# A change to a kernel

A Trainium2 kernel in raw Bass for eight cores. Each change is traced through the code before it is run; then its result is given, and at the end why.

## The inputs

From the reference program:

~~~python
kernel_name = 'mk_decoder_preln_d2_seqx_r8_5d44d4'
~~~

The reference program's inputs, by name, type and shape, before any split over the cores:

~~~text
x: float32 [128, 64, 128]
ctx_1024: float32 [128, 64, 128]
L0_attn_Wq: float32 [128, 128]
L0_attn_Wk: float32 [128, 128]
L0_attn_Wv: float32 [128, 128]
L0_attn_Wo: float32 [128, 128]
L0_xattn_igate_w: float32 [8, 384]
L0_xattn_igate_b: float32 [8]
L0_xattn_fgate_w: float32 [8, 384]
L0_xattn_fgate_b: float32 [8]
L0_xattn_ln_scale: float32 [128]
L0_ffn_gate_w: float32 [8, 128]
L0_ffn_W1: float32 [8, 192, 128]
L0_ffn_W2: float32 [8, 128, 96]
L0_ffn_Ws1: float32 [384, 128]
L0_ffn_Ws2: float32 [128, 192]
L1_attn_ln_gamma: float32 [128]
L1_attn_ln_beta: float32 [128]
L1_attn_Wq: float32 [128, 128]
L1_attn_bq: float32 [128]
L1_attn_Wk: float32 [128, 128]
L1_attn_bk: float32 [128]
L1_attn_Wv: float32 [128, 128]
L1_attn_bv: float32 [128]
L1_attn_Wo: float32 [128, 128]
L1_attn_bo: float32 [128]
L1_xattn_Wq: float32 [128, 128]
L1_xattn_bq: float32 [128]
L1_xattn_Wk: float32 [128, 128]
L1_xattn_bk: float32 [128]
L1_xattn_Wv: float32 [128, 128]
L1_xattn_bv: float32 [128]
L1_xattn_Wo: float32 [128, 128]
L1_xattn_bo: float32 [128]
L1_ffn_wg1: float32 [128, 32]
L1_ffn_bg1: float32 [32]
L1_ffn_wg2: float32 [32, 40]
L1_ffn_bg2: float32 [40]
L1_ffn_We: float32 [20, 128, 128]
L1_ffn_be: float32 [20, 128]
~~~

## The kernel

This version passes the check below. Parts that the changes do not touch are left out, as marked.

~~~python
import concourse.bass as bass
from concourse import mybir
from contextlib import ExitStack
fp32 = mybir.dt.float32
bf16 = mybir.dt.bfloat16
ALU = mybir.AluOpType
ACT = mybir.ActivationFunctionType
AX = mybir.AxisListType
CORES = 8
P = 128
SEQ = 64
BPT = P // SEQ
D = 128
LN_EPS = 1e-5
TG = 2
NB = TG * BPT
TOK = TG * P
# ... lines 18 to 22 left out
class Bank:
    def __init__(self, ap):
        self.ap, self.left = ap, None
    def claim(self, pe):
        if self.left:
            pe.wait_ge(*self.left)
class Idle:
    def __init__(self, g):
        self.zeros, self.set = g.sb("idle_zeros", [P, P], bf16), g.sem("idle_set")
    def setup_pool(self, pool):
        pool.memset(self.zeros[:, :], 0.0).then_inc(self.set, 1)
    def work(self, pe, bank, count):
# ... lines 35 to 41 stand in the diff
        self.now = None
    def use(self, act, name):
        if self.now != name:
            act.preload_act_table_set(name)
        self.now = name
class LayerNorm:
    def __init__(self, g, name, tiles, by_pool=(), twice=False):
        self.eps, self.tables, self.by_pool, self.twice = g.ln_eps, g.tables, by_pool, twice
        self.roots_of = 2 if twice else 1
        if by_pool:
            self.v, self.halves = (g.sb(f"{name}_{k}", [P, self.roots_of, TG]) for k in ("shifted", "halves"))
# ... lines 53 to 59 left out
    def setup_pool(self, pool):
        if self.by_pool:
            pool.memset(self.halves[:, :, :], -0.5).then_inc(self.halves_set, 1)
# ... lines 63 to 69 left out
    def roots(self, act, first):
        q = slice(first, first + TG)
# ... lines 72 to 81 left out
    def powers(self, pool, first, call):
        q = slice(first, first + TG)
# ... lines 84 to 91 left out
        pool.tensor_tensor(self.rstd[:, :, q], v[:, :, :], self.halves[:, :, :], ALU.pow).then_inc(self.root_step, 1)
# ... lines 93 to 102 left out
def linear_attention(g):
    HD = 8
    NH = D // HD
    KVW = D + NH
    EVERY = 2
    NORM, PROJECT, ROPE, SUMS, OUT, WEIGH, FINAL, ADD = 1, 2, 3, 4, 5, 6, 7, 8
    N = g.tiles // TG
    BY_DVE = 2
    s = Stage()
    ln = LayerNorm(g, "la_ln", g.tiles)
    wqkv, wo, rope_c, rope_s, kv_mask = (g.c[k] for k in ("la_wqkv", "la_wo", "rope_c", "rope_s", "kv_mask"))
    xn = g.sb("la_xn", [P, TG, D])
    xnT = g.sb("la_xnT", [D, TOK])
# ... lines 116 to 131 stand in the diff
     qT_done, o_done, den_step, at_done, atT_ready, atT_done, y_done, x_new) = (
        g.sem("la_" + k) for k in (
            "ones_set", "xn_done", "xnT_ready", "xnT_done", "qkv_done", "rope_ab", "rope_sum", "v_done", "qk_done",
            "kv_sum", "kvm_done", "qT_ready", "qT_done", "o_done", "den_step", "at_done", "atT_ready", "atT_done",
            "y_done", "x_new"))
    s.x_ready = lambda j: (x_new, j + 1)
    s.added = lambda j: EVERY * j + ADD
# ... lines 139 to 149 stand in the diff
                ln.wait_roots(engine, j)
                if j >= 1:
                    engine.wait_ge(xnT_ready, j)
                for k in range(TG):
                    engine.tensor_scalar(xn[:, k, :], g.x[:, TG * j + k, :], ln.mean(TG * j + k), ln.scale(TG * j + k),
                                         ALU.subtract, ALU.mult).then_inc(xn_done, 1)
    def pe(pe, t):
        for j in group(t, PROJECT):
            if j == 1:
                g.idle.work(pe, qkv_b[0], 6)
            pe.wait_ge(xnT_done, j + 1)
# ... lines 161 to 167 stand in the diff
            pe.wait_ge(qk_done, j + 1)
            qT_b.claim(pe)
            for k in range(TG):
# ... lines 171 to 186 stand in the diff
            y_b.claim(pe)
            for k in range(TG):
                mm = pe.matmul(y_ps[:, D * k:D * k + D], atT[:, P * k:P * k + P], wo[:, :], start=True, stop=True)
            mm.then_inc(y_done, 1)
            y_b.left = (x_new, j + 1)
        for j in group(t, NORM):
            pe.wait_ge(xn_done, TG * j + TG)
            xnT_b.claim(pe)
            for k in range(TG):
                mm = pe.transpose(xnT_ps[:, P * k:P * k + P], xn[:, k, :], g.ident[:, :])
# ... lines 197 to 203 stand in the diff
            for k in range(TG):
                for h in range(BPT):
                    r = slice(SEQ * h, SEQ * h + SEQ)
                    mm = pe.matmul(o_ps[r, k, :], qT[:, P * k + SEQ * h:P * k + SEQ * h + SEQ], kvm[:, k, h, :], start=True, stop=True)
            mm.then_inc(o_done, 1)
            o_b.left = (at_done, j + 1)
        for j in group(t, WEIGH):
            g.idle.work(pe, y_b, 4 if j == N - 1 else 0)
            pe.wait_ge(at_done, j + 1)
            y_b.claim(pe)
# ... lines 214 to 216 left out
            y_b.left = (atT_done, j + 1)
    def act(act, t):
        for j in group(t, FINAL):
# ... lines 220 to 222 left out
            act.activation(atT[:, :], y_ps, ACT.Copy).then_inc(atT_done, 1)
        for j in group(t, OUT):
# ... lines 225 to 227 left out
            act.activation(qT[:, :], qT_ps, ACT.Copy).then_inc(qT_done, 1)
        for j in group(t, SUMS):
# ... lines 230 to 232 left out
            act.activation(qk[:, :, :], ra[:, :, :], ACT.Relu).then_inc(qk_done, 1)
# ... lines 234 to 236 left out
            ln.roots(act, TG * j)
        for j in group(t, NORM):
            act.wait_ge(xnT_ready, j + 1)
            if j >= 1:
# ... lines 241 to 253 stand in the diff
            pool.wait_ge(rope_ab, 2 * j + 2)
            av = ra[:, :, :].rearrange("p t (n two) -> p (t n) two", two=2)
            bv = rb[:, :, :].rearrange("p t (n two) -> p (t n) two", two=2)
            pool.tensor_tensor(av, av, bv[:, :, ::-1], ALU.add).then_inc(rope_sum, 1)
    def dve(dve, t):
# ... lines 259 to 262 left out
        for j in group(t, WEIGH):
# ... lines 264 to 266 left out
            dve.tensor_scalar(den[:, :, :], o_ps[:, :, D:KVW], 1e-6, None, ALU.add).then_inc(den_step, 1)
# ... lines 268 to 270 left out
            dve.tensor_tensor(at[:, :, :].rearrange("p t (h e) -> p t h e", h=NH),
                              o_ps[:, :, 0:D].rearrange("p t (h e) -> p t h e", h=NH),
                              den[:, :, :].unsqueeze(3).to_broadcast([P, TG, NH, HD]), ALU.mult).then_inc(at_done, 1)
# ... lines 274 to 277 left out
        for j in group(t, ROPE):
# ... lines 279 to 283 left out
            for to, angles in ((ra, rope_c), (rb, rope_s)):
                dve.tensor_tensor(to[:, :, :], qkv_ps[:, :, 0:2 * D], angles[:, :].unsqueeze(1).to_broadcast([P, TG, 2 * D]),
                                  ALU.mult).then_inc(rope_ab, 1)
        for j in group(t, OUT):
# ... lines 288 to 290 left out
            dve.tensor_tensor(kvm[:, :, :, :], kv_ps, kv_mask[:, :].unsqueeze(1).unsqueeze(1).to_broadcast([D, TG, BPT, KVW]),
                              ALU.mult).then_inc(kvm_done, 1)
    s.pe, s.act, s.pool, s.dve, s.setup_pool = pe, act, pool, dve, setup_pool
    return s
def mlstm(g, x_ready):
    N = g.tiles // TG
    NH, HD = 8, 16
    HP = NH // 2
    VW = HD + 1
    GW = 32
# ... lines 301 to 304 left out
    EVERY = 4
    EXP, WEIGH, VALUES, LAST = 1, 1, 2, 4
# ... lines 307 to 311 left out
    causal = g.sb("ml_causal16", [P, SEQ], bf16)
# ... lines 313 to 320 left out
    ones, zeros = g.sb("ml_ones", [P, SEQ]), g.sb("ml_zeros", [P, SEQ])
    f_abs, f_min, cs, gg, cm, floor = (g.sb("ml_" + k, [P, SEQ]) for k in ("f_abs", "f_min", "cs", "gg", "cm", "floor"))
# ... lines 323 to 326 left out
    ln, ln_h = LayerNorm(g, "ml_ln", g.tiles), LayerNorm(g, "ml_lnh", TG, by_pool=[N - 1])
    row_b, out_b = g.main[0:NB], g.main[4:6]
# ... lines 329 to 331 left out
    s_all = g.main_all[:, 0:HP, 0:TOK].rearrange("p h (b t) -> p h b t", b=NB)
    e_all = g.main_all[:, 0:NB, TOK:TOK + HP * SEQ]
# ... lines 334 to 337 left out
    (consts_set, vB_set, casts_done, q_done, qT_in_ps, kT_in_ps, qT_done, kT_done, kE_done, vB_done, gates_ready, f_step,
     gate_step, argL_done, argR_done, scores_ready, exps_done, c_done, fl_ready, fl_done, pv_done, den_step, h_done, hn_done, x_new) = (
        g.sem("ml_" + k) for k in (
            "consts_set", "vB_set", "casts_done", "q_done", "qT_in_ps", "kT_in_ps", "qT_done", "kT_done", "kE_done", "vB_done",
            "gates_ready", "f_step", "gate_step", "argL_done", "argR_done", "scores_ready", "exps_done", "c_done", "fl_ready", "fl_done",
            "pv_done", "den_step", "h_done", "hn_done", "x_new"))
# ... lines 344 to 348 left out
    def prepared(t, step):
        steps = lambda j: FIRST_STEPS if j == 0 else SECOND_STEPS if j == 1 else STEPS
        return [j for j in range(N) if t == EVERY * j - steps(j)[step]]
    def group(t, lag):
        return only((t - lag) // EVERY, N) if (t - lag) % EVERY == 0 else ()
    def tile(t, lag):
        return [(j, k) for k in range(TG) for j in group(t, lag + k)]
    def setup_pool(pool):
        ln_h.setup_pool(pool)
        pool.memset(ones[:, :], 1.0).then_inc(consts_set, 1)
        pool.memset(zeros[:, :], 0.0).then_inc(consts_set, 1)
# ... lines 360 to 365 left out
    def pool(pool, t):
        if t == EVERY * (N - 1) + LAST + 1:
            ln_h.powers(pool, 0, N - 1)
        for j in prepared(t, "args"):
# ... lines 370 to 372 left out
            pool.tensor_tensor(argL[:, j % 2, :, :], gg[:, :].unsqueeze(1).to_broadcast([P, 2, SEQ]),
                               m_par[:, :].unsqueeze(2).to_broadcast([P, 2, SEQ]), ALU.mult).then_inc(argL_done, 1)
            pool.wait_ge(gate_step, j * 6 + 5)
            pool.tensor_tensor(argR[:, j % 2, :, :], cm[:, :].unsqueeze(1).to_broadcast([P, HP, SEQ]),
                               m_hp[:, :].unsqueeze(2).to_broadcast([P, HP, SEQ]), ALU.mult).then_inc(argR_done, 1)
            pool.wait_ge(argR_done, j + 1)
        for j in prepared(t, "masks"):
# ... lines 380 to 384 left out
            for h2 in range(2):
                pool.tensor_tensor(kE[:, j % 2, :, h2, :], by_row(kT[:, :]), m_h2[:, h2:h2 + 1].unsqueeze(2).to_broadcast([D, NB, SEQ]),
                                   ALU.mult).then_inc(kE_done, 1)
            pool.wait_ge(kE_done, 2 * j + 2)
        for j in prepared(t, "values"):
# ... lines 390 to 392 left out
            if j >= 2:
                pool.wait_ge(pv_done, TG * (j - 1))
            for h2 in range(2):
                r = slice(SEQ * h2, SEQ * h2 + SEQ)
# ... lines 397 to 400 left out
    def act(act, t):
# ... lines 402 to 425 left out
        for j in prepared(t, "q_copy"):
# ... lines 427 to 429 left out
            act.activation(qT[:, j % 2, :], qT_ps, ACT.Copy).then_inc(qT_done, 1)
        for j in prepared(t, "k_copy"):
# ... lines 432 to 435 left out
            act.activation(kT[:, :], kT_ps, ACT.Copy).then_inc(kT_done, 1)
# ... lines 437 to 441 left out
    def pe(pe, t):
        for j in group(t, 0):
# ... lines 444 to 458 left out
            for b in range(NB):
                r = slice(GW * b, GW * b + GW)
                pe.matmul(e_ps[b], argL[r, u, :, :], ones_hp[r, :, :], start=False, stop=False,
                          tile_position=(GW * b, 0), skip_group_check=True)
            pe.wait_ge(argR_done, j + 1)
            for b in range(NB):
                r = slice(GW * b, GW * b + GW)
                mm = pe.matmul(e_ps[b], ones_h2[r, :, :], argR[r, u, :, :], start=False, stop=True,
                               tile_position=(GW * b, 0), skip_group_check=True)
# ... lines 468 to 470 left out
        for j, k in tile(t, VALUES):
# ... lines 472 to 482 left out
            mm.then_inc(pv_done, 1)
# ... lines 484 to 495 left out
        for j in prepared(t, "gates"):
# ... lines 497 to 502 left out
            for gate, to in ((1, f_ps), (0, i_ps)):
                for b in range(NB):
                    pe.matmul(to[GW * b:GW * b + GW, :], wg[:, 0, gate, :], qT[:, j % 2, SEQ * b:SEQ * b + SEQ], start=True, stop=False,
                              tile_position=(0, GW * b), skip_group_check=True)
                for b in range(NB):
                    mm = pe.matmul(to[GW * b:GW * b + GW, :], wgc[:, gate, :], kT[:, SEQ * b:SEQ * b + SEQ], start=False, stop=True,
                                   tile_position=(0, GW * b), skip_group_check=True)
# ... lines 510 to 526 left out
    def normalise(dve, j):
        o = g.main_all[:, 4:6, 0:NH * VW].rearrange("p t (h v) -> p t h v", v=VW)
        sums = o[:, :, :, HD]
        dve.wait_ge(pv_done, TG * j + TG)
# ... lines 531 to 540 left out
        dve.tensor_tensor(h[:, j % 2, :, :].rearrange("p t (h e) -> p t h e", h=NH), o[:, :, :, 0:HD],
                          den[:, :, :].unsqueeze(3).to_broadcast([P, TG, NH, HD]), ALU.mult).then_inc(h_done, 1)
    def dve(dve, t):
        for j in group(t, WEIGH):
            dve.wait_ge(exps_done, j + 1)
            if j >= 1:
                dve.wait_ge(pv_done, TG * j)
# ... lines 548 to 563 left out
        for j in prepared(t, "stats"):
            dve.wait_ge(*x_ready(j))
            ln.statistics(dve, group_rows(g, j))
            if j == 0:
                dve.wait_ge(g.mid, 16)
                dve.tensor_copy(causal[:, :], causal32[:, :]).then_inc(casts_done, 1)
# ... lines 570 to 578 left out
        for j in prepared(t, "scans"):
# ... lines 580 to 596 left out
            dve.tensor_tensor_scan(cm[:, :], zeros[:, :], gg[:, :], -1e30, ALU.add, ALU.max).then_inc(gate_step, 1)
# ... lines 598 to 600 left out
            dve.tensor_tensor(floor[:, :], cs[:, :], cm[:, :], ALU.add).then_inc(gate_step, 1)
    s.pe, s.act, s.pool, s.dve, s.setup_pool = pe, act, pool, dve, setup_pool
    return s
def router(g, name, hidden, x_ready, warm):
    if hidden:
        ROOTS, NORM, TURN, COPY, HIDDEN, GELU, LOGITS, BEST, EXP, SECOND, WEIGHTS = 0, 1, 1, 2, 2, 3, 3, 4, 4, 5, 6
    else:
        ROOTS, NORM, TURN, COPY, LOGITS, BEST, EXP, SECOND, WEIGHTS = 1, 2, 3, 4, 5, 6, 7, 7, 8
    N, EVERY = g.tiles // TG, 4
# ... lines 610 to 612 left out
    E = 20 if hidden else 8
# ... lines 614 to 687 left out
    def act_first(act, t):
        for j in group(t, COPY):
            act.wait_ge(tr_ready, j + 1)
            act.activation(xT[:, TOK * j:TOK * j + TOK], tr_ps, ACT.Copy).then_inc(xT_done, 1)
# ... lines 692 to 724 left out
    def dve(dve, t):
# ... lines 726 to 734 left out
        for b in block(t, BEST):
            dve.wait_ge(lg_ready, b + 1)
            if hidden:
                dve.tensor_tensor(lg[:, :, :], lg_ps, bg2.unsqueeze(1).to_broadcast([P, BT, E]), ALU.add).then_inc(lg_done, 1)
# ... lines 739 to 753 left out
def silu_experts(g, router, x_ready):
    N, E, UNITS = g.tiles // TG, 8, 8
    SILU, HIDDEN, WEIGHT, WEIGH, DOWN, HB = 1, 2, 3, 4, 5, 4
# ... lines 757 to 760 left out
    UP = 3
# ... lines 762 to 768 left out
    hid = g.sb("se_hid", [P, HB, TOK])
    hw = g.sb("se_hw", [P, 2, TOK])
    yT = g.sb("se_yT", [D, TOK])
    up_b, b_b, out_b = g.main[0:UP], g.main[3:5], g.main[5]
    f0 = g.front[0]
    rw_ps = f0.ap[0:E + 1, 0:TOK]
    turn_b = lambda k: f0 if k < N - 1 else out_b
# ... lines 776 to 781 left out
    ALL = N * UNITS
# ... lines 783 to 788 left out
    def group(t, lag):
        return only((t - lag) // UNITS, N) if (t - lag) % UNITS == 0 else ()
    def act(act, t):
        for k in range(3):
            if t == CASTS[k]:
# ... lines 794 to 796 left out
                act.activation(sel[PARTS[k], :, :], sel32, ACT.Copy).then_inc(casts_done, 1)
        for k in group(t, OUT):
# ... lines 799 to 801 left out
            act.activation(yT[:, :], out_ps, ACT.Copy).then_inc(yT_done, 1)
# ... lines 803 to 808 left out
        for k in group(t, 0):
            act.wait_ge(cleared, 3)
            act.wait_ge(rwT_ready, k + 1)
            act.activation(rw[PARTS[0], k % 2, :], rw_ps, ACT.Copy).then_inc(rw_part, 1)
        for k in group(t, 1):
            act.wait_ge(rw_part, k * 4 + 2)
            act.activation(rw[PARTS[1], k % 2, :], rest[:, :], ACT.Copy).then_inc(rw_part, 1)
    def pe(pe, t):
        for n in only(t, ALL):
            k, unit = n // UNITS, n % UNITS
            bank = up_b[n % UP]
# ... lines 820 to 823 left out
            bank.claim(pe)
            for half in range(2):
                mm = pe.matmul(bank.ap[:, TOK * half:TOK * half + TOK], w1[:, half, unit, :], xT[:, TOK * k:TOK * k + TOK],
                               start=True, stop=True)
            mm.then_inc(up_ready, 1)
            bank.left = (hid_done, n + 1)
        for k in group(t, 0):
# ... lines 831 to 833 left out
            f0.claim(pe)
# ... lines 835 to 837 left out
            f0.left = (rw_part, k * 4 + 2)
        for n in only(t - WEIGHT, ALL):
            k, unit = n // UNITS, n % UNITS
            bank = b_b[n % 2]
            if n == 0:
                pe.wait_ge(casts_done, 3)
            if unit == 0:
                g.idle.work(pe, bank, 5 if k == N - 1 else 0)
                pe.wait_ge(rw_part, k * 4 + 4)
            bank.claim(pe)
            pe.matmul(bank.ap[:, 0:TOK], sel[:, unit, :], rw[:, k % 2, :], start=True, stop=True).then_inc(b_ready, 1)
            bank.left = (hw_done, n + 1)
        for n in only(t - DOWN, ALL):
            k, unit = n // UNITS, n % UNITS
            pe.wait_ge(hw_done, n + 1)
            if unit == 0:
                out_b.claim(pe)
            mm = pe.matmul(out_ps, w2[:, unit, :], hw[:, n % 2, :], start=(unit == 0), stop=(unit == UNITS - 1))
            mm.then_inc(part_done, 1)
            if unit == UNITS - 1:
                out_b.left = (yT_done, k + 1)
        for k in group(t, OUT):
            pe.wait_ge(yT_done, k + 1)
            turn_b(k).claim(pe)
# ... lines 862 to 864 left out
            turn_b(k).left = (x_new, k + 1)
    def dve(dve, t):
# ... lines 867 to 870 left out
        for n in only(t - HIDDEN, ALL):
            dve.wait_ge(silu_done, n + 1)
            if n >= HB:
                dve.wait_ge(hw_done, n - HB + 1)
            dve.tensor_tensor(hid[:, n % HB, :], up_b[n % UP].ap[:, 0:TOK], act_g[:, n % 2, :], ALU.mult).then_inc(hid_done, 1)
        for n in only(t - WEIGH, ALL):
# ... lines 877 to 880 left out
            dve.tensor_tensor(hw[:, n % 2, :], b_b[n % 2].ap[:, 0:TOK], hid[:, n % HB, :], ALU.mult).then_inc(hw_done, 1)
# ... lines 882 to 889 left out
def softmax_attentions(g, x_ready):
    G, M, HD = 4, 4, 8
    H, W = G * M, M * SEQ
    HB, VW = H // 2, HD + 1
    OWN = g.tiles // TG
    GROUPS, PAIRS, PPG = 2 * OWN, 2 * g.tiles, TG
    GH = G // 2
    HALF = GH * W
    PREP, PAUSE = 8, 3
    MAX, EXP, TURN, VALUES = 1, 2, 3, 5
    WEIGH, FINAL, ADD = 9, 10, 11
    SCALE = 1.0 / HD ** 0.5
    s = Stage()
    causal = lambda j: j < OWN
# ... lines 904 to 909 stand in the diff
    wqk = {n: v["wqk"] for n, v in W_.items()}
    m_member = W_["sa"]["cols"][:, 8:12]
    rope, cm32 = g.c["at_rope"], g.c["at_causal"]
    ln = LayerNorm(g, "at_ln", 2 * g.tiles, by_pool=(0, 1), twice=True)
    base = g.sb("at_base", [P, 2, TG])
    cm = g.sb("at_cm16", [P, SEQ], bf16)
# ... lines 916 to 919 left out
    ra = g.sb("at_ra", [D, 2, 2, TOK])
    rb = g.sb("at_rb", [D, 2, TOK])
    km = g.sb("at_km", [D, 2, NB, M, SEQ])
    VBS = 3
    vB = g.sb("at_vB", [P, VBS, NB, HB, 2 * VW])
    nm = g.sb("at_nm", [P, 2, G, M])
    prob = g.sb("at_prob", [P, 2, G, W])
    pT = g.sb("at_pT", [P, 2, 2, HALF])
# ... lines 928 to 936 stand in the diff
    (casts_done, bias_ready, ybias_done, setup_done, an_done, r_step, base_done, x_based, aT_ready, aT_done,
     qk_ready, qk_out, qk2_ready, rb_done, rope_done, v_ready, vB_done, mask_done, km_done, s_ready, nm_done, sub_done, exp_done,
     pT_ready, pT_done, pv_done, rden_done, at_done, at_turned, atT_done,
     y_ready, x_new) = (g.sem("at_" + k) for k in (
        "casts_done", "bias_ready", "ybias_done", "setup_done", "an_done", "r_step", "base_done",
        "x_based", "aT_ready", "aT_done", "qk_ready", "qk_out", "qk2_ready", "rb_done", "rope_done", "v_ready", "vB_done",
        "mask_done", "km_done", "s_ready", "nm_done", "sub_done", "exp_done", "pT_ready", "pT_done", "pv_done", "rden_done", "at_done", "at_turned",
        "atT_done", "y_ready", "x_new"))
    SET = 3
    s.x_ready = lambda j: (x_new, OWN + j + 1)
    before = lambda j: x_ready(j) if causal(j) else (x_new, j - OWN + 1)
    by_row = lambda m: m.rearrange("p (b s) -> p b s", b=NB)
# ... lines 949 to 954 stand in the diff
    other = lambda t, lag: [j for j in group(t, lag) if not causal(j)]
    def measured(t):
        return [j for j in group(t, -PREP) if j not in ln.by_pool] + [j for j in group(t, -PREP - 1) if j in ln.by_pool]
    def q_k_done(j):
        return (rope_done, 2 * j + 2) if causal(j) else (qk_out, 2 * j + 2)
    def setup_pool(pool):
# ... lines 961 to 963 left out
        for half in range(2):
            ones = vB[SEQ * half:SEQ * half + SEQ, :, :, :, VW * half + HD:VW * half + VW]
            pool.memset(ones, 1.0).then_inc(setup_done, 1)
        pool.wait_ge(setup_done, SET)
    def pool(pool, t):
# ... lines 969 to 971 left out
        for j in own(t, -1) + other(t, -2):
            pool.wait_ge(*q_k_done(j))
            if j >= 2:
                pool.wait_ge(s_ready, 2 * PPG * (j - 1))
            for m in range(M // 2, M):
                pool.tensor_tensor(km[:, j % 2, :, m, :], by_row(ra[:, j % 2, 1, :]),
                                   m_member[:, m:m + 1].unsqueeze(2).to_broadcast([D, NB, SEQ]), ALU.mult).then_inc(mask_done, 1)
        for j in own(t, -2):
            for k in range(2):
                pool.wait_ge(rb_done, 2 * j + 1 + k)
                pool.tensor_tensor(ra[:, j % 2, k, :], ra[:, j % 2, k, :], rb[:, k, :], ALU.add).then_inc(rope_done, 1)
        for j in group(t, -5):
            if j == 0:
                pool.wait_ge(ybias_done, 2)
            pool.wait_ge(*((base_done, TG * j + TG) if causal(j) else (an_done, TG * j + TG)))
            rows = g.x[:, TG * local(j):TG * local(j) + TG, :]
            pool.tensor_tensor(rows, ybias[:, 0 if causal(j) else 1, :].unsqueeze(1).to_broadcast([P, TG, D]), rows,
                               ALU.add).then_inc(x_based, 1)
    def values_by_member(act, j):
# ... lines 991 to 993 left out
        if j >= VBS:
            act.wait_ge(pv_done, 2 * PPG * (j - VBS + 1))
        v = (f1 if causal(j) else f0).ap[:, 0:TOK]
        for h in range(BPT):
            src = v[SEQ * h:SEQ * h + SEQ, :].rearrange("p (t n two e) -> p t n two e", t=TG, two=2, e=HD)
            for half in range(2):
                dst = vB[SEQ * half:SEQ * half + SEQ, j % VBS, :, :, VW * half:VW * half + HD].rearrange("p (t h) n e -> p t h n e", h=BPT)
                op = act.activation(dst[:, :, h, :, :], src[:, :, :, half, :], ACT.Copy)
        op.then_inc(vB_done, 1)
    def act(act, t):
        for j in group(t, FINAL):
# ... lines 1005 to 1007 left out
            act.activation(atT[:, :], y_ps, ACT.Copy).then_inc(atT_done, 1)
        for j in own(t, 0):
            values_by_member(act, j)
        for j in other(t, -3):
            act.wait_ge(qk_ready, j + 1)
            act.wait_ge(s_ready, 2 * PPG * (j - 1))
            for k in range(2):
                act.activation(ra[:, j % 2, k, :], f1.ap[:, TOK * k:TOK * k + TOK], ACT.Identity,
                               bias=W_["xa"]["cols"][:, k:k + 1]).then_inc(qk_out, 1)
        for k, half in halves(t, EXP):
            g.tables.use(act, Tables.EXP_LN)
            act.wait_ge(sub_done, 2 * k + half + 1)
            p = prob[:, k % 2, GH * half:GH * half + GH, :]
            act.activation(p, p, ACT.Exp, scale=SCALE).then_inc(exp_done, 1)
        for k, half in halves(t, TURN):
            act.wait_ge(pT_ready, 2 * k + half + 1)
            if k >= 2:
                act.wait_ge(pv_done, 2 * (k - 2) + half + 1)
            act.activation(pT[:, k % 2, half, :], pT_b.ap, ACT.Copy).then_inc(pT_done, 1)
        for j in group(t, -5):
# ... lines 1028 to 1030 left out
            if causal(j):
                cols = W_["sa"]["cols"]
                act.activation(acT[:, 0, :], f0.ap[:, 0:TOK], ACT.Identity, bias=cols[:, 6:7], scale=cols[:, 5:6]).then_inc(aT_done, 1)
            else:
                act.activation(acT[:, :, :], f0.ap.rearrange("p (k n) -> p k n", k=2), ACT.Copy).then_inc(aT_done, 1)
        for j in own(t, -1) + other(t, -2):
            act.wait_ge(*q_k_done(j))
            if j >= 2:
                act.wait_ge(s_ready, 2 * PPG * (j - 1))
            for m in range(M // 2):
                op = act.activation(km[:, j % 2, :, m, :], by_row(ra[:, j % 2, 1, :]), ACT.Copy, scale=m_member[:, m:m + 1])
# ... lines 1042 to 1047 left out
    def pe(pe, t):
        if t == -PREP - 1:
            pe.wait_ge(casts_done, 3)
            f1.claim(pe)
# ... lines 1052 to 1054 left out
            f1.left = (ybias_done, 2)
        for k, half in halves(t, TURN):
            g.idle.work(pe, pT_b, 1)
            pe.wait_ge(exp_done, 2 * k + half + 1)
            pT_b.claim(pe)
            for c in range(4):
                gr, pr = GH * half + c // 2, c % 2
# ... lines 1062 to 1088 stand in the diff
            f0.claim(pe)
            for k in range(TG):
                mm = pe.transpose(f0.ap[:, P * k:P * k + P], an[:, k, :], g.ident[:, :])
            if not causal(j):
                if j == OWN:
# ... lines 1094 to 1097 left out
            f0.left = (aT_done, j + 1)
        for j in own(t, -1) + other(t, -4):
            bank = f1 if causal(j) else f0
            pe.wait_ge(aT_done, j + 1)
            bank.claim(pe)
            for k in range(TG):
                mm = pe.matmul(bank.ap[:, D * k:D * k + D], acT[:, 0 if causal(j) else 1, P * k:P * k + P], W_[name(j)]["wv"],
                               start=True, stop=True)
            mm.then_inc(v_ready, 1)
            bank.left = (vB_done, j + 1)
        for j in group(t, -4):
            n = name(j)
            pe.wait_ge(aT_done, j + 1)
            f1.claim(pe)
            pe.matmul(f1.ap[:, 0:TOK], wqk[n][:, 0, :], acT[:, 0, :], start=True, stop=True)
            pe.matmul(f1.ap[:, TOK:2 * TOK], wqk[n][:, 1, :], acT[:, 0 if causal(j) else 1, :], start=True, stop=True).then_inc(qk_ready, 1)
            f1.left = (qk_out, 2 * j + 2)
            if causal(j):
                f0.claim(pe)
                for k in range(2):
# ... lines 1118 to 1136 stand in the diff
            pe.wait_ge(at_done, j + 1)
            f1.claim(pe)
            for k in range(TG):
                mm = pe.transpose(y_ps[:, P * k:P * k + P], at[:, k, :], g.ident[:, :])
            mm.then_inc(at_turned, 1)
            f1.left = (atT_done, j + 1)
        for j in group(t, FINAL):
            pe.wait_ge(atT_done, j + 1)
            f1.claim(pe)
# ... lines 1146 to 1148 left out
            f1.left = (x_new, j + 1)
    def rotate(dve, j, part):
        bank, dst, ready, done = ((f1, ra[:, j % 2], qk_ready, qk_out), (f0, rb, qk2_ready, rb_done))[part]
        dve.wait_ge(ready, j + 1)
        if part == 0 and j >= 2:
            dve.wait_ge(s_ready, 2 * PPG * (j - 1))
        if part == 1 and j >= 1:
            dve.wait_ge(rope_done, 2 * j)
        for k in range(2):
            c = 2 * part + k
            dve.scalar_tensor_tensor(out=by_row(dst[:, k, :]), in0=by_row(bank.ap[:, TOK * k:TOK * k + TOK]),
                                     scalar=W_["sa"]["cols"][:, c:c + 1], in1=rope[:, part, :].unsqueeze(1).to_broadcast([D, NB, SEQ]),
                                     op0=ALU.add, op1=ALU.mult).then_inc(done, 1)
    def dve(dve, t):
        if t == -PREP - 2:
            dve.wait_ge(g.late, 16)
            dve.tensor_copy(cm[:, :], cm32).then_inc(casts_done, 1)
            for k, n in enumerate(("sa", "xa")):
                dve.tensor_copy(bvb[:, k, :], W_[n]["cols"][:, 4:5].to_broadcast([D, P])).then_inc(casts_done, 1)
# ... lines 1168 to 1178 left out
        for j in group(t, WEIGH):
            dve.wait_ge(pv_done, 2 * PPG * (j + 1))
            if j >= 1:
                dve.wait_ge(at_turned, j)
            dve.reciprocal(rden[:, :, :], o_heads[:, :, :, HD]).then_inc(rden_done, 1)
            dve.wait_ge(rden_done, j + 1)
            dve.tensor_tensor(at[:, :, :].rearrange("p t (h e) -> p t h e", h=H), o_heads[:, :, :, 0:HD],
                              rden[:, :, :].unsqueeze(3).to_broadcast([P, TG, H, HD]), ALU.mult).then_inc(at_done, 1)
# ... lines 1187 to 1197 stand in the diff
        for j in group(t, -7):
            mean, r = ln.mv[:, TG * j:TG * j + TG, 0], ln.rstd[:, 0, TG * j:TG * j + TG]
            ln.wait_roots(dve, j)
            if j >= 1:
                dve.wait_ge(aT_ready, j)
            if causal(j):
                dve.tensor_scalar(base[:, 0, :], r, 1.0, None, ALU.add).then_inc(r_step, 1)
                dve.scalar_tensor_tensor(out=base[:, 1, :], in0=mean, scalar=-1.0, in1=r, op0=ALU.mult, op1=ALU.mult).then_inc(r_step, 1)
            for k in range(TG):
                n = TG * j + k
                dve.tensor_scalar(an[:, k, :], g.x[:, TG * local(j) + k, :], ln.mean(n), ln.rstd[:, 1, n:n + 1] if causal(j) else ln.scale(n),
                                  ALU.subtract, ALU.mult).then_inc(an_done, 1)
            if causal(j):
# ... lines 1211 to 1221 left out
def linear_experts(g, router, out_tokens):
    E, C = 20, 4
    CH = E // C
    BY_ACT, BY_DVE = (1, 3), (0, 2, 4)
    N = g.tiles
    EARLY = 3
    PAIR, BIAS, FOLD, ADD = 3, 5, 5, 6
    HURRIED, LAST = N - 2, N - 1
    s = Stage()
    we, be, rw, xT = g.c["le_we"], g.c["le_be"], g.rw["r1"], g.xT["r1"]
    rwT = g.sb("le_rwT", [E, N // TG, TOK])
# ... lines 1233 to 1235 left out
    e_b = lambda n, c: g.main[(CH * n + c) % 4 if n < 2 else c]
    b_b, rwT_b = g.main[5], g.front[1]
# ... lines 1238 to 1240 left out
    def tile(t, lag=0):
        return only((t - lag) // 2, N) if (t - lag) % 2 == 0 else ()
    def group(t, lag):
        return only((t - lag) // (2 * TG), N // TG) if (t - lag) % (2 * TG) == 0 else ()
    def products(t):
        return [(n, c) for n in tile(t) for c in range(EARLY)] + [(n, c) for n in tile(t, 1) for c in range(EARLY, CH)]
    def sync(sp):
        for j in range(N // TG):
            sp.wait_ge(x_new, TG * j + TG)
            sp.dma_start(out_tokens[:, TG * j:TG * j + TG, :], g.x[:, TG * j:TG * j + TG, :]).then_inc(g.stored, 16)
        sp.wait_ge(g.stored, 16 * (N // TG))
    def act(act, t):
        for j in group(t, 4):
            act.wait_ge(rwT_ready, j + 1)
            act.activation(rwT[:, j, :], rwT_b.ap[0:E, 0:TOK], ACT.Copy).then_inc(rwT_done, 1)
        for n, c in products(t - 1):
            if c in BY_ACT:
# ... lines 1258 to 1262 left out
                for e in range(C):
                    d = slice(D * e, D * e + D)
                    op = act.activation(prod[:, n % 2, c, d], e_b(n, c).ap[:, d], ACT.Copy, scale=rw[:, n, C * c + e:C * c + e + 1])
                op.then_inc(act_prod, 1)
    def pe(pe, t):
        for n, c in products(t):
            bank = e_b(n, c)
            if n == 0:
                pe.wait_ge(g.last, 16)
            if n % TG == 0 and c == 0:
                g.idle.work(pe, bank, 8 if n == N - TG else 0)
                pe.wait_ge(*router.xT_ready(n // TG))
            bank.claim(pe)
            pe.matmul(bank.ap, xT[:, P * n:P * n + P], we[:, c, :], start=True, stop=True).then_inc(e_ready, 1)
            bank.left = (act_prod, n * 2 + BY_ACT.index(c) + 1) if c in BY_ACT else (dve_prod, n * 3 + BY_DVE.index(c) + 1)
        for j in group(t, 2):
            pe.wait_ge(*router.rw_ready(j))
            rwT_b.claim(pe)
# ... lines 1281 to 1283 left out
            rwT_b.left = (rwT_done, j + 1)
        for n in tile(t, BIAS):
            pe.wait_ge(rwT_done, n // TG + 1)
            b_b.claim(pe)
            pe.matmul(b_b.ap[:, 0:D], rwT[:, n // TG, P * (n % TG):P * (n % TG) + P], be, start=True, stop=True).then_inc(b_ready, 1)
            b_b.left = (part_done, n + 1)
# ... lines 1290 to 1311 left out
    def dve(dve, t):
# ... lines 1313 to 1321 left out
        for n, c in products(t - 1):
            if c in BY_DVE:
# ... lines 1324 to 1328 left out
                dve.tensor_tensor(prod[:, n % 2, c, :].rearrange("p (e d) -> p e d", e=C),
                                  e_b(n, c).ap.rearrange("p (e d) -> p e d", e=C),
                                  rw[:, n, C * c:C * c + C].unsqueeze(2).to_broadcast([P, C, D]), ALU.mult).then_inc(dve_prod, 1)
# ... lines 1332 to 1364 left out
def unpacked(g, tile, keys, shapes):
    at = 0
    for key in keys:
        shape = shapes[key]
# ... lines 1369 to 1378 left out
def decoder_kernel(nc, w, shapes, x_tokens, ctx_tokens, ctx_rows, out_tokens, tiles):
    g = Stage()
    with ExitStack() as held:
        g.tiles = tiles
        g.sb = lambda name, shape, dt=fp32: held.enter_context(nc.sbuf_tensor(name, shape, dt))
# ... lines 1384 to 1390 left out
        g.ident16 = g.sb("ident16", [P, P], bf16)
# ... lines 1392 to 1396 left out
        psum = held.enter_context(nc.psum_tensor("psum", [P, 8, 512], fp32))
        banks = [Bank(psum[:, k, :]) for k in range(8)]
        g.main_all, g.main, g.front = psum, banks[0:6], banks[6:8]
# ... lines 1400 to 1407 left out
        g.idle = Idle(g)
# ... lines 1409 to 1417 left out
        g.sb = whole
# ... lines 1419 to 1433 left out
        with nc.Block() as blk:
# ... lines 1435 to 1455 left out
            def _(pe):
                pe.wait_ge(g.idle.set, 1)
# ... lines 1458 to 1474 left out
            def _(dve):
                dve.wait_ge(g.first, 16)
                dve.tensor_copy(g.ident16[:, :], g.ident).then_inc(ident16_done, 1)
# ... lines 1478 to 1517 left out
def laid_out(inputs):
# ... lines 1519 to 1545 left out
    for name, src, extra in (("sa", "L1_attn", True), ("xa", "L1_xattn", False)):
        wq, wk = i[src + "_Wq"], i[src + "_Wk"]
        bq, bk = i[src + "_bq"], i[src + "_bk"]
        qk = [wq, wk] + ([wq[:, partner], wk[:, partner]] if extra else [])
# ... lines 1550 to 1590 left out
~~~

## The check

Each version is built for the chip and then run in the instruction-level simulator with its race detector on. The run must end, and the outputs must be finite and agree with the reference within bounds. A version can fail by a data race, a semaphore race, a deadlock, NaN or inf, wrong values, a read of memory that it has not written, or a refusal by the build. The simulator fills memory that was never written with NaN and refuses most reads of bytes that still belong to an earlier tile. The race detector takes semaphore waits and drains, with what follows from them, as order. Queue order serves between TensorE's matmuls and transposes, except in the row-tile case below; on another engine it does not order a compute instruction's write after an earlier compute instruction's read, whatever the distance. It also counts as data races, when nothing orders them, two engines on one PSUM bank and 32-partition quadrant, reads included; two matmuls from different row tiles of one tiling mode into one bank and quadrant; and two Pool instructions in which different Q7 cores both read or both write the same 16 partitions, the cores being counted from each operand's start partition. A wait on an engine's compute instruction covers its earlier compute instructions. Most reads of SBUF or PSUM bytes last written under another tensor's name are refused, padding included.

## Change 1, to the kernel above

~~~diff
--- before.py
+++ after.py
@@ -35,7 +35,7 @@
         if count:
             bank.claim(pe)
         for _ in range(count):
-            pe.matmul(bank.ap, self.zeros[:, :], self.zeros[:, :].unsqueeze(1).to_broadcast([P, 4, P]), start=True, stop=True)
+            pe.matmul(bank.ap, self.zeros[:, :], self.zeros[:, :].unsqueeze(1).to_broadcast([P, bank.ap.shape[-1] // P, P]), start=True, stop=True)
 class Tables:
     EXP_LN, SILU, GELU = "natural_log_exp_and_others", "silu_and_others", "gelu_and_others"
     def __init__(self):
@@ -116,16 +116,16 @@
     ra = g.sb("la_ra", [P, TG, 2 * D])
     rb = g.sb("la_rb", [P, TG, 2 * D])
     qk = g.sb("la_qk", [P, TG, 2 * D])
-    vo = g.sb("la_vo", [P, TG, BPT, KVW])
+    vo = g.sb("la_vo", [P, TG, KVW])
     qT = g.sb("la_qT", [D, TOK])
     kvm = g.sb("la_kvm", [D, TG, BPT, KVW])
     den = g.sb("la_den", [P, TG, NH])
     at = g.sb("la_at", [P, TG, D])
     atT = g.sb("la_atT", [D, TOK])
-    qkv_b, kv_b, o_b, y_b = g.main[0:TG], g.main[2:2 + TG], g.main[4], g.main[5]
+    qkv_b, kv_b, o_b, y_b = g.main[0:TG], g.main[2:2 + BPT], g.main[4], g.main[5]
     xnT_b, qT_b = g.front
     qkv_ps = g.main_all[:, 0:TG, 0:3 * D]
-    kv_ps = g.main_all[:, 2:2 + TG, 0:BPT * KVW].rearrange("p t (b n) -> p t b n", b=BPT)
+    kv_ps = g.main_all[:, 2:2 + BPT, 0:TG * KVW].rearrange("p b (t n) -> p t b n", t=TG)
     xnT_ps, qT_ps, y_ps = (b.ap[:, 0:TOK] for b in (xnT_b, qT_b, y_b))
     o_ps = o_b.ap[:, 0:TG * KVW].rearrange("p (t n) -> p t n", t=TG)
     (ones_set, xn_done, xnT_ready, xnT_done, qkv_done, rope_ab, rope_sum, v_done, qk_done, kv_sum, kvm_done, qT_ready,
@@ -139,11 +139,7 @@
     def group(t, lag):
         return only((t - lag) // EVERY, N) if (t - lag) % EVERY == 0 else ()
     def setup_pool(pool):
-        pool.memset(vo[:, :, :, :], 0.0).then_inc(ones_set, 1)
-        pool.wait_ge(ones_set, 1)
-        for b in range(BPT):
-            pool.memset(vo[SEQ * b:SEQ * b + SEQ, :, b, D:KVW], 1.0).then_inc(ones_set, 1)
-        pool.wait_ge(ones_set, 1 + BPT)
+        pool.memset(vo[:, :, D:KVW], 1.0).then_inc(ones_set, 1)
     def normalise(engine, t, groups):
         for j in group(t, NORM):
             if j in groups:
@@ -161,7 +157,7 @@
             for k in range(TG):
                 qkv_b[k].claim(pe)
                 mm = pe.matmul(qkv_ps[:, k, :], xnT[:, P * k:P * k + P], wqkv[:, :], start=True, stop=True)
-                qkv_b[k].left = (v_done, BPT * (j + 1))
+                qkv_b[k].left = (v_done, j + 1)
             mm.then_inc(qkv_done, 1)
         for j in group(t, SUMS):
             g.idle.work(pe, qT_b, 4 if j == N - 1 else 0)
@@ -171,16 +167,20 @@
                 mm = pe.transpose(qT_ps[:, P * k:P * k + P], qk[:, k, 0:D], g.ident[:, :])
             mm.then_inc(qT_ready, 1)
             qT_b.left = (qT_done, j + 1)
-            pe.wait_ge(v_done, BPT * (j + 1))
+            pe.wait_ge(v_done, j + 1)
             if j == 0:
-                pe.wait_ge(ones_set, 1 + BPT)
-            for k in range(TG):
-                kv_b[k].claim(pe)
-                mm = pe.matmul(kv_ps[:, k, :, :], qk[:, k, D:2 * D], vo[:, k, :, :], start=True, stop=True)
-                kv_b[k].left = (kvm_done, j + 1)
+                pe.wait_ge(ones_set, 1)
+            for b in range(BPT):
+                kv_b[b].claim(pe)
+            for k in range(TG):
+                for b in range(BPT):
+                    r = slice(SEQ * b, SEQ * b + SEQ)
+                    mm = pe.matmul(kv_ps[:, k, b, :], qk[r, k, D:2 * D], vo[r, k, :], start=True, stop=True, tile_position=(SEQ * b, 0))
             mm.then_inc(kv_sum, 1)
+            for b in range(BPT):
+                kv_b[b].left = (kvm_done, j + 1)
         for j in group(t, FINAL):
-            g.idle.work(pe, y_b, 2)
+            g.idle.work(pe, y_b, 1)
             pe.wait_ge(atT_done, j + 1)
             if j == 0:
                 pe.wait_ge(g.early, 16 * g.EARLY)
@@ -197,7 +197,7 @@
             mm.then_inc(xnT_ready, 1)
             xnT_b.left = (xnT_done, j + 1)
         for j in group(t, OUT):
-            g.idle.work(pe, o_b, 2)
+            g.idle.work(pe, o_b, 2 if j == N - 1 else 0)
             pe.wait_ge(qT_done, j + 1)
             pe.wait_ge(kvm_done, j + 1)
             o_b.claim(pe)
@@ -241,13 +241,10 @@
                 act.wait_ge(qkv_done, j)
             act.activation(xnT[:, :], xnT_ps, ACT.Copy).then_inc(xnT_done, 1)
         for j in group(t, ROPE):
-            act.wait_ge(ones_set, 1 + BPT)
             act.wait_ge(rope_ab, 2 * j + 2)
             if j >= 1:
                 act.wait_ge(kv_sum, j)
-            for h in range(BPT):
-                r = slice(SEQ * h, SEQ * h + SEQ)
-                act.activation(vo[r, :, h, 0:D], qkv_ps[r, :, 2 * D:3 * D], ACT.Copy).then_inc(v_done, 1)
+            act.activation(vo[:, :, 0:D], qkv_ps[:, :, 2 * D:3 * D], ACT.Copy).then_inc(v_done, 1)
     def pool(pool, t):
         normalise(pool, t, range(BY_DVE, N))
         for j in group(t, ROPE):
@@ -904,6 +901,7 @@
     name = lambda j: "sa" if causal(j) else "xa"
     starts = [2 * PPG * j + (0 if causal(j) else PAUSE) for j in range(GROUPS)]
     half_at = {starts[k // PPG] + 2 * (k % PPG) + half: (k, half) for k in range(PAIRS) for half in range(2)}
+    pair_at = {starts[k // PPG] + 2 * (k % PPG): k for k in range(PAIRS)}
     s.ticks = starts[-1] + 2 * PPG
     s.added = lambda j: starts[OWN + j] + ADD
     W_ = {n: {k: g.c[f"{n}_{k}"] for k in ("wqk", "wv", "wo", "bo", "cols")} for n in ("sa", "xa")}
@@ -928,9 +926,10 @@
     rden = g.sb("at_rden", [P, TG, H])
     at = g.sb("at_at", [P, TG, D])
     atT = g.sb("at_atT", [D, TOK])
-    s_b, pT_b, at_b = g.main[0:4], g.main[4], g.main[5]
+    pT_b, at_b = g.main[4], g.main[5]
+    s_b = [[Bank(g.main[gr].ap[:, W * u:W * u + W]) for gr in range(G)] for u in range(2)]
     f0, f1 = g.front
-    scores = lambda half: g.main_all[:, GH * half:GH * half + GH, 0:W].rearrange("p g (m k) -> p g m k", m=M)
+    scores = lambda k, half: g.main_all[:, GH * half:GH * half + GH, W * (k % 2):W * (k % 2) + W].rearrange("p g (m k) -> p g m k", m=M)
     o_ps = at_b.ap[:, 0:PPG * H * VW].rearrange("p (t n) -> p t n", t=PPG)
     o_heads = o_ps.rearrange("p t (h v) -> p t h v", v=VW)
     y_ps = f1.ap[:, 0:TOK]
@@ -949,6 +948,8 @@
     local = lambda j: j % OWN
     def halves(t, lag):
         return (half_at[t - lag],) if t - lag in half_at else ()
+    def pair(t, lag):
+        return (pair_at[t - lag],) if t - lag in pair_at else ()
     def group(t, lag):
         return (starts.index(t - lag),) if t - lag in starts else ()
     own = lambda t, lag: [j for j in group(t, lag) if causal(j)]
@@ -1062,27 +1063,32 @@
                 mm = pe.transpose(pT_b.ap[:, P * c:P * c + P], prob[:, k % 2, gr, P * pr:P * pr + P], g.ident[:, :])
             mm.then_inc(pT_ready, 1)
             pT_b.left = (pT_done, 2 * k + half + 1)
-        for k, half in halves(t, 0):
+        for k in pair(t, 0):
             j = k // PPG
             u = j % 2
-            if k % PPG == 0 and half == 0:
-                g.idle.work(pe, s_b[0], 3 if j < 3 else 0)
+            banks = s_b[k % 2]
+            if k == 0:
+                for gr in range(G):
+                    g.main[gr].claim(pe)
+            if k % PPG == 0:
+                g.idle.work(pe, banks[0], 6 if j < 3 else 0)
                 pe.wait_ge(km_done, j + 1)
                 pe.wait_ge(mask_done, M // 2 * (j + 1))
-            for gr in range(GH * half, GH * half + GH):
-                s_b[gr].claim(pe)
-                if causal(j):
-                    pe.matmul(s_b[gr].ap[:, 0:W], g.ident16[:, :], cm[:, :].unsqueeze(1).to_broadcast([P, M, SEQ]),
+            for gr in range(G):
+                banks[gr].claim(pe)
+            if causal(j):
+                for gr in range(G):
+                    pe.matmul(banks[gr].ap, g.ident16[:, :], cm[:, :].unsqueeze(1).to_broadcast([P, M, SEQ]),
                               start=True, stop=False, skip_group_check=True)
-            for gr in range(GH * half, GH * half + GH):
+            for gr in range(G):
                 f = slice(M * HD * gr, M * HD * gr + M * HD)
                 for i in range(BPT):
                     b = k % PPG * BPT + i
-                    mm = pe.matmul(s_b[gr].ap[SEQ * i:SEQ * i + SEQ, 0:W], ra[f, u, 0, SEQ * b:SEQ * b + SEQ], km[f, u, b, :, :],
+                    mm = pe.matmul(banks[gr].ap[SEQ * i:SEQ * i + SEQ, :], ra[f, u, 0, SEQ * b:SEQ * b + SEQ], km[f, u, b, :, :],
                                    start=not causal(j), stop=True, tile_position=(M * HD * gr, SEQ * i), skip_group_check=True)
-            mm.then_inc(s_ready, 1)
-            for gr in range(GH * half, GH * half + GH):
-                s_b[gr].left = (sub_done, 2 * k + half + 1)
+            mm.then_inc(s_ready, 2)
+            for gr in range(G):
+                banks[gr].left = g.main[gr].left = (sub_done, 2 * k + gr // GH + 1)
         for j in group(t, -6):
             g.idle.work(pe, f0, 4 if j < 3 else 0)
             pe.wait_ge(an_done, TG * j + TG)
@@ -1118,19 +1124,19 @@
                     mm = pe.matmul(f0.ap[:, TOK * k:TOK * k + TOK], wqk[n][:, 2 + k, :], acT[:, 0, :], start=True, stop=True)
                 mm.then_inc(qk2_ready, 1)
                 f0.left = (rb_done, 2 * j + 2)
-        for k, half in halves(t, VALUES):
+        for k in pair(t, VALUES):
             j = k // PPG
-            pe.wait_ge(pT_done, 2 * k + half + 1)
-            if k % PPG == 0 and half == 0:
+            pe.wait_ge(pT_done, 2 * k + 2)
+            if k % PPG == 0:
                 pe.wait_ge(vB_done, j + 1)
                 at_b.claim(pe)
-            for c in range(HB // 2):
-                n = HB // 2 * half + c
+            for n in range(HB):
+                half, c = n // (HB // 2), n % (HB // 2)
                 for i in range(BPT):
                     q = slice(SEQ * i, SEQ * i + SEQ)
                     mm = pe.matmul(o_ps[q, k % PPG, 2 * VW * n:2 * VW * n + 2 * VW], pT[:, k % 2, half, P * c + SEQ * i:P * c + SEQ * i + SEQ],
                                    vB[:, j % VBS, k % PPG * BPT + i, n, :], start=True, stop=True, tile_position=(0, SEQ * i))
-            mm.then_inc(pv_done, 1)
+            mm.then_inc(pv_done, 2)
             at_b.left = (at_done, j + 1)
         for j in group(t, WEIGH):
             g.idle.work(pe, f1, 5 if j == GROUPS - 1 else 0)
@@ -1187,11 +1193,11 @@
         for k, half in halves(t, MAX):
             gs = slice(GH * half, GH * half + GH)
             dve.wait_ge(s_ready, 2 * k + half + 1)
-            dve.tensor_reduce(nm[:, k % 2, gs, :], scores(half), AX.X, ALU.max).then_inc(nm_done, 1)
+            dve.tensor_reduce(nm[:, k % 2, gs, :], scores(k, half), AX.X, ALU.max).then_inc(nm_done, 1)
             dve.wait_ge(nm_done, 2 * k + half + 1)
             if k >= 2:
                 dve.wait_ge(pT_ready, 2 * (k - 2) + half + 1)
-            dve.tensor_tensor(prob[:, k % 2, gs, :].rearrange("p g (m k) -> p g m k", m=M), scores(half),
+            dve.tensor_tensor(prob[:, k % 2, gs, :].rearrange("p g (m k) -> p g m k", m=M), scores(k, half),
                               nm[:, k % 2, gs, :].unsqueeze(3).to_broadcast([P, GH, M, SEQ]), ALU.subtract).then_inc(sub_done, 1)
         for j in own(t, -3):
             rotate(dve, j, 1)
~~~

### Trace

**Step 1. The hunks in order.**
- `Idle.work`: the moving operand becomes `[P, bank.ap.shape[-1] // P, P]`.
- `linear_attention` buffers: `vo` becomes `[P, TG, KVW]`. `kv_b` and `kv_ps` now give each row half b a bank (main[2+b]), with tile k inside it.
- `setup_pool`: one memset of the ones columns, and `ones_set` ends at 1.
- PE of linear attention: `v_done` thresholds become j + 1, kv matmuls run as row tiles with `tile_position=(SEQ*b, 0)`, and idle counts change.
- Act ROPE: one copy into `vo`, and the `ones_set` wait is gone.
- `softmax_attentions`: adds `pair_at` and `pair`. `s_b` becomes two sets of four half-bank `Bank` objects, and `scores(k, half)` picks columns by k % 2.
- PE scores and values: run once per pair, and `s_ready` and `pv_done` rise by 2.
- DVE MAX: reads through `scores(k, half)`.

**Step 2. Idle shape.** A full bank has last extent 512, so 512 // 128 = 4, as before. A half bank `g.main[gr].ap[:, W*u:W*u+W]` has W = 4 * 64 = 256, giving 2, and [P, 2, 128] fills 256 columns. The sizes match.

**Step 3. `vo` contents.** KVW = 128 + 16 = 144. Pool writes `vo[:, :, 128:144]` and act writes `vo[:, :, 0:128]`, which are disjoint bytes, so dropping act's `ones_set` wait leaves no overlap. PE reads all 144 columns after `pe.wait_ge(v_done, j + 1)` and, at j == 0, `pe.wait_ge(ones_set, 1)`. One memset raises it to 1. Both producers are covered.

For reuse, act still waits `kv_sum, j` before the copy of trip j. At j = 1 that is kv_sum 1, raised by the last kv matmul of trip 0.

**Step 4. kv matmuls.** Do two row tiles land in one bank and quadrant? k=0,b=0 writes bank 2 columns 0:144; k=0,b=1 writes bank 3 columns 0:144; k=1 writes columns 144:288 of the same two. Row tile 0 only ever touches bank 2 and row tile 64 only bank 3, so no bank is shared across row tiles. 288 fp32 fit in a bank.

Every matmul has `start=True`. The PSUM page of the Trainium skill says this clears bits over the whole bank but not data. Column group 0 is already complete and is not added to again, so its values survive.

The old zeros in `vo` limited block b to its own 64 rows; the row slice `r` does that now. `kv_ps[:, k, b, :]` keeps the p t b n index order, so the DVE mask multiply gets the same elements. Values agree.

**Step 5. qkv banks.** `qkv_b[k].left = (v_done, j + 1)`. Act copies after `rope_ab, 2j + 2`, so v_done j + 1 also covers the DVE reads of that bank. All old increments were BPT per trip and the new one is 1. The printed waits are consistent; omitted lines could hold another v_done wait, which is not assumed.

**Step 6. Counts in attention.** `s_ready` rises by 2 per pair: after pair k it is 2k + 2. DVE waits for 2k + half + 1, met by the same instruction for both halves. `pv_done` goes likewise, and act's `pv_done >= 2*(k-2) + half + 1` is met by pair k-2. `WEIGH` waits 2 * PPG * (j+1) = 4 at j = 0, reached by pair 1. The thresholds can be reached.

**Step 7. Ticks and deadlock.** Values of pair k run at lag 5 and need `pT_done` 2k + 2. Act TURN of half 1 runs at 1 + 3 = lag 4, so it is earlier. The second values pair comes at 2 + 5 = 7, before WEIGH at 9. Score claims name pair k-2, whose half-1 subtraction is at tick t - 2. No cycle appears.

**Step 8. Are the half banks safe against DVE?** `banks = s_b[k % 2]`. Pair 0 uses columns 0:256 of main[0..3] and pair 1 uses columns 256:512 of the same main[0..3]. These are one physical bank each. Pair k claims only `banks[gr].claim(pe)`.

First trips: at k = 0, tick 0, the four `g.main[gr]` are claimed; `banks[gr].left` of set 0 is None. The matmuls then raise s_ready to 2 and set `banks[gr].left = g.main[gr].left = (sub_done, ...)` on set 0 and on main. At k = 1, tick 2, `if k == 0` is false, `k % PPG == 0` is false, and set 1 has `left` None. PE therefore waits for nothing in this block and issues the mask matmul into main[0] columns 256:512 across all 128 partitions.

Meanwhile DVE, at tick 1 for half 0 and tick 2 for half 1, runs `tensor_reduce(nm..., scores(0, half))` and the subtraction, both reading main[0..3] columns 0:256 on all partitions.

**Step 9. Does some other PE wait order them?** PE TURN at tick 2 asks for half_at[-1], which is absent, so there is no exp_done wait. After pair 0's matmuls, printed attention PE work at ticks 0 and 1 waits on aT_done and on the f0 and f1 claims (`aT_done` and `vB_done`). None names `sub_done` or follows a DVE MAX of pair 0. The group at -6 for j = 2 sits at tick 2 after the pair block.

A middle trip, k = 5: set 1 was last left by pair 3, so the claim waits `sub_done` 7 or 8. TURN just before it waits exp_done for pair 3 half 1 (8). Pair 4 needs sub_done 9 and 10, and no wait reaches that. The last pair is the same: its claim covers only pair k-2. The claims keep column halves apart but not banks.

**Step 10. Does disjoint column range excuse it?** The PSUM page says a TensorE write and a VectorE read on one bank and quadrant collide even at disjoint columns. The check counts that as a data race. Nothing orders the pair 1 matmuls against the pair 0 reads, and the detector needs only that missing order.

**Step 11. Other places.** The idle call on `banks[0]` at k = 2 writes main[0] while DVE may read pair 1, the same fault. `start=True` clearing the bits of the other half is harmless, since that pair's matmuls are already issued and complete. The score matmuls keep row tile gr in bank gr alone. The last `g.main[gr].left` covers later stages.

**Step 12. Weighing.** The linear-attention hunks close, and no missing write or cycle was found. The unguarded PE writes of pair k against the DVE reads of pair k-1 in the same physical banks recur for every k from 1. The forecast is a data race of the PSUM bank kind, first at pair 1.

Verdict before the run: it fails with a data race (chance of passing: 5 in 100).

### Result

The version failed with a data race.

~~~text
PsumBankConflict: PSUM bank conflict (core 0): DVE READ(psum) and the earlier PE WRITE(psum) both use PSUM bank 0, partitions 0-31, and nothing orders them: the earlier instruction is PE instruction #657 and engine DVE is only synchronized with PE instructions through #652.
Prior Instruction I-1891 :  PE Matmult out=[dt.float32@psum_set+256:[[4096, 128], [1, 256]]] in=[dt.bfloat16@at_cm16_set:[[64, 128], [0, 4], [1, 64]], dt.bfloat16@ident16_set:[[128, 128], [1, 128]]] start_tensor_calc=True stop_tensor_calc=False tile_size=(128, 128) tile_position=(0, 0) 
Current Instruction I-4108 : DVE TensorReduce wait:S[at_s_ready]>=1 out=[dt.float32@at_nm_set:[[32, 128], [1, 8]]] in=[dt.float32@psum_set:[[4096, 128], [512, 2], [64, 4], [1, 64]]] op=AluOpType.max axis=AxisListType.X  update:S[at_nm_done]++1
~~~

## Trying a fix

Steps 8 and 9 found this: PE #657, pair 1's mask matmul at `psum+256`, is unordered with DVE's `at_s_ready>=1` reduction of bank 0, synchronized only through #652. Every pair must claim `g.main[gr]`, one tick later, so that its last counted subtraction belongs to an earlier tick.

~~~diff
--- before.py
+++ after.py
@@ -1064,11 +1064,10 @@
             mm.then_inc(pT_ready, 1)
             pT_b.left = (pT_done, 2 * k + half + 1)
-        for k in pair(t, 0):
+        for k in pair(t, 1):
             j = k // PPG
             u = j % 2
             banks = s_b[k % 2]
-            if k == 0:
-                for gr in range(G):
-                    g.main[gr].claim(pe)
+            for gr in range(G):
+                g.main[gr].claim(pe)
             if k % PPG == 0:
                 g.idle.work(pe, banks[0], 6 if j < 3 else 0)
~~~

The main banks' `left` names pair k-1's subtractions, so idle, mask and score writes all follow the DVE reads of their bank. At lag 1 the latest awaited subtraction is from the previous tick, which avoids a wait on DVE's current tick. `s_ready` keeps its totals, and its first reader is in the same tick. The remaining risk is a left-out same-tick dependency or a fault in the other hunks that this one hid; a pass is likely. Chance of passing: 85 in 100.

The patched version passed the check.

The run confirms that claiming `g.main[gr]` for every pair cures the simulated race; the patched version was not run on a chip. "Every pair must claim" and "one tick later" overstate: pair `PPG * OWN` was already ordered by TURN's `exp_done` wait, and no run tested the lag alone. The overlap of pair k's scores with DVE's reads of pair k-1 is given up. The inner `banks[gr].claim(pe)` is now redundant.

## Why change 1 failed

The rule, from the check and the Trainium skill's PSUM page, is that a bank and quadrant admit one engine at a time, disjoint columns included. Before the change `s_b` was `g.main[0:4]`, one claim record per physical bank, so each pair's matmuls waited for the previous pair's `sub_done` on that bank. A chip would be harmed when the accesses coincide: the page measures a `PSUM_COLLISION` error for TensorE writes against VectorE reads, with colliding reads mostly returning wrong data (this kernel not run there).

The trace in hindsight. The forecast was right. Steps 8 and 9 found the missing wait, and step 10 applied the bank rule. Step 12 overstates the reach when it says the fault recurs for every k from 1: at the first pair after the pause, k = PPG * OWN, PE TURN has already waited for `exp_done` of pair k-1's half 1 at an earlier tick, and act raises that count only after the pair's last `sub_done`, so that pair is ordered. The idle call on `banks[0]` at k = 2, named in step 11, is the same fault; in the patched version the four `g.main[gr].claim(pe)` calls stand before it and cover pair 1's subtractions. The pass also settles the linear-attention hunks, the row-tile split and the counts raised by 2 for the simulator, since those stay. Step 5 left open whether left-out lines hold other `v_done` waits.

To carry over. When a change splits a PSUM bank into halves for double buffering with a claim record per half, check that every access by one engine to one half is ordered, directly or through other waits, against every other engine's accesses to the other half in the same quadrant, since the hazard is by bank and quadrant.
